# A change to a kernel

A Trainium2 kernel in raw Bass. Each change is traced through the code before it is run; then its result is given, and at the end why.

## The kernel

This version passes the check below. Parts that the changes do not touch are left out, as marked.

~~~python
from contextlib import ExitStack
import concourse.bass as bass
from concourse import mybir
F32 = mybir.dt.float32
F32R = mybir.dt.float32r
BF16 = mybir.dt.bfloat16
F16 = mybir.dt.float16
I32 = mybir.dt.int32
U32 = mybir.dt.uint32
ALU = mybir.AluOpType
ACT = mybir.ActivationFunctionType
AX = mybir.AxisListType
P = 128
B, N, C = 8, 1024, 128
T = N // P
# ... lines 16 to 20 left out
HALF = (12, 13)
E_MOE, H_MOE = 32, 32
NH, D, NE = 4, 32, 4
HC = E_MOE * H_MOE // P
NREL, TENC = 5, 64
NEG = -9000000000000000.0
BIG = 1.0e30
LOW = -3.0e38
EPS = 1e-5
EPS_FFN = 1e-8
SCALE = float(D) ** 0.5
SLOPE = 0.2
RSQRT_MAGIC = float(0x5F3759DF)
PAIRS = NE * NH // 2
HALF_N = N // 2
# ... lines 36 to 58 left out
def maps_jobs(slot):
# ... lines 60 to 72 left out
    for c in range(2):
        q, r = divmod(k - OT_AT[c], STEPS)
        if r == 0 and 0 <= q < PAIRS:
            jobs.append(("oT", q, c))
    for e in range(NE):
        if slot == MASK_AT(e) + 3:
            jobs += [("gT", e, c) for c in range(2)]
        if slot == MASK_AT(e) + 5:
            jobs.append(("gate", e))
    if s == Q_AT and p % 2 == 0 and p // 2 + 1 < NE:
# ... lines 83 to 89 stand in the diff
        for c in range(2):
            u.append((reader, (name, c), w_rd))
    def norm(which):
        for m in range(LN_UNITS):
            u.append(("dve", ("ln", which, m), 1.2 if m in (0, 1, LN_UNITS - 1) else 0.4))
# ... lines 95 to 107 left out
    for half in range(2):
        for c in range(HC):
            u.append(("pe", ("h", half, c), 1.1))
            if c >= 1:
                u.append(("act", ("h", half, c - 1), 0.1))
        u.append(("act", ("h", half, HC - 1), 0.6))
        for t in range(HT):
# ... lines 115 to 120 stand in the diff
        if 0 <= i - 2 < T:
            both_at = i - 2
            for c in range(2):
                u.append(("pe", ("pT", both_at, c), 0.5))
            for c in range(2):
                u.append(("act", ("pT", both_at, c), 0.6))
# ... lines 127 to 147 left out
def search_units():
    u = []
    for t in range(T + 1):
        if t < T:
            if t == 0:
# ... lines 153 to 159 stand in the diff
            u.append(("dve", ("idx", t), 0.4))
        if t >= 1:
# ... lines 162 to 167 stand in the diff
    if slot < len(PROJECTIONS):
        return ROOM_PROJECTIONS
    return ROOM_MAXES if slot < HEAD else 1.0 if slot < HEAD + ALL else ROOM_DRAIN
def lay(units, begin, end):
# ... lines 172 to 196 left out
MAPS_NO, MAPS_TAKEN = count_jobs([n for s in range(SLOTS_ALL) for n in maps_jobs(s)])
FIRST_NO, FIRST_TAKEN = count_jobs(dict.fromkeys(ring_job(n) for s in FIRST for e, n in s if e == "pe"))
MAPS_BUFS, FIRST_BUFS = 3, 2
# ... lines 200 to 208 left out
def build(nc, a, out):
    with ExitStack() as ctx:
        def sb(name, shape, dt=F32):
            return ctx.enter_context(nc.sbuf_tensor(name, shape, dt))
        def wb(name, shape, dt=F32):
            return work.enter_context(nc.sbuf_tensor(name, shape, dt))
# ... lines 215 to 220 stand in the diff
            return ap[bass.ds(start, n), :].rearrange("(t p) c -> p t c", p=P)
        ident = sb("ident", [P, P])
        identb = sb("identb", [P, P], BF16)
        ones = sb("ones", [1, P])
# ... lines 225 to 229 left out
        w_gnn = sb("w_gnn", [P, 2, C])
        b_gnn = sb("b_gnn", [1, C])
        w_route = sb("w_route", [P, E_MOE])
        b_route = sb("b_route", [1, E_MOE])
        w1 = sb("w1", [P, HC * P])
        b1 = sb("b1", [P, HC])
# ... lines 236 to 244 stand in the diff
        wq = sb("wq", [P, NE, P])
        wk = sb("wk", [P, P])
        wv = sb("wv", [P, P])
        w_gate = sb("w_gate", [P, NE, NH * NE])
# ... lines 249 to 262 left out
        adj_t = [wb(f"adj{i}", [P, N], I32) for i in range(2)]
        pri = [wb(f"pri{i}", [P, N], F16) for i in range(2)]
        top = wb("top", [P, T, 32])
        idx = wb("idx", [P, T, SLOTS], U32)
        feats = [wb(f"feats{i}", [P, HALF[i], C]) for i in range(2)]
# ... lines 268 to 274 stand in the diff
        lots = wb("lots", [1, 2])
        group_above = wb("group_above", [1, 6])
        group_slots = wb("group_slots", [1, 6])
        xn = wb("xn", [P, T, C])
        x1 = wb("x1", [P, T, C])
        xT = wb("xT", [P, N])
# ... lines 281 to 286 left out
        stats = wb("stats", [P, T, 6])
        mv = wb("mv", [P, T, 2])
        nv = wb("nv", [P, T * NH])
        ry = wb("ry", [P, T * NH])
        ra = wb("ra", [P, T * NH])
        rm2 = wb("rm2", [P, T, 2])
        rmax = wb("rmax", [P, T])
        rsum = wb("rsum", [P, T])
        rinv = wb("rinv", [P, T])
        adj2 = [wb(f"adj2_{i}", [P, N], I32) for i in range(2)]
# ... lines 297 to 299 left out
        scratch = wb("scratch", [P, 4, N])
        hid = scratch[:, :, :].rearrange("p n s -> p (n s)").rearrange("p (c s) -> p c s", c=HC)
        zt = [scratch[:, i, :] for i in range(2)]
# ... lines 303 to 318 left out
        gT = wb("gT", [P, N])
# ... lines 320 to 325 left out
        ring_m = [work.enter_context(nc.psum_tensor(f"ring_m{i}", [P, HALF_N], F32)) for i in range(MAPS_BUFS)]
        ring_f = [work.enter_context(nc.psum_tensor(f"ring_f{i}", [P, HALF_N], F32)) for i in range(FIRST_BUFS)]
# ... lines 328 to 330 left out
        def sem(name):
            s = ctx.enter_context(nc.semaphore(name))
            sems.append(s)
            return s
        w_in = sem("w_in")
        consts = sem("consts")
        act_step = sem("act_step")
        vec_m = sem("vec_m")
        vec_f = sem("vec_f")
        vec_s = sem("vec_s")
# ... lines 341 to 346 stand in the diff
        x_in = sem("x_in")
        m_ready = sem("m_ready")
        m_act = sem("m_act")
        m_vec = sem("m_vec")
# ... lines 351 to 353 left out
        xn_ready = sem("xn_ready")
        v_done = sem("v_done")
        oh_read = sem("oh_read")
        adj2_in = [sem(f"adj2_in{i}") for i in range(2)]
        edge_done = sem("edge_done")
        z_time = sem("z_time")
        z_leaky = sem("z_leaky")
        z_exp = sem("z_exp")
# ... lines 362 to 373 left out
        stored = sem("stored")
# ... lines 375 to 379 left out
        def first_taken(eng, name):
            eng.wait_ge(f_act if reader(name) == "act" else f_vec, FIRST_TAKEN[name])
        main_sems = list(sems)
        def clear(group=main_sems):
            nc.all_engine_barrier()
            nc.sync.sem_clear(range(group[0].num, group[0].num + len(group)))
            nc.all_engine_barrier()
        def chain(eng, signal):
            count = [0]
            def step(ins):
                count[0] += 1
                ins.then_inc(signal, 1)
                eng.wait_ge(signal, count[0])
            return step
# ... lines 394 to 402 left out
        def rsqrt(step, y, v, t, eps):
            step(nc.vector.tensor_scalar(v, v, eps, None, ALU.add))
            step(nc.vector.tensor_scalar(t.bitcast(I32), v.bitcast(I32), 1, None, ALU.logical_shift_right))
            step(nc.vector.tensor_scalar(y.bitcast(I32), t.bitcast(I32), -1.0, RSQRT_MAGIC, ALU.mult, ALU.add))
            step(nc.vector.tensor_scalar(v, v, -0.5, None, ALU.mult))
            for _ in range(3):
# ... lines 409 to 415 stand in the diff
                for dst, src in (
                    (w_gnn[:, :, :], a["L0_gnn_W"].rearrange("(k p) o -> p k o", p=P)),
                    (b_gnn[:, :], a["L0_gnn_b"]), (w_route[:, :], a["L0_ffn_router_w"]), (b_route[:, :], a["L0_ffn_router_b"]),
# ... lines 419 to 425 stand in the diff
                    (b_gate[:, :], a["L1_ffn_gate_b"].broadcast_to([P, NH * NE])),
                    (ln_g[:, :], a["L1_ffn_ln_g"].broadcast_to([P, D])), (ln_b[:, :], a["L1_ffn_ln_b"].broadcast_to([P, D])),
                    (fn_g[:, :], a["L1_ffn_fnorm_g"].broadcast_to([P, D])),
                    (fn_b[:, :], a["L1_ffn_fnorm_b"].broadcast_to([P, D])),
                    (w_fgate[:, :], a["L1_ffn_fgate_w"]),
                ):
                    sp.dma_start(dst, src).then_inc(w_in, 16)
                    loads.append(dst)
                sp.wait_ge(consts, 1)
                for n in range(NH):
# ... lines 436 to 442 left out
                    ):
                        sp.dma_start(dst, src).then_inc(w_in, 16)
# ... lines 445 to 447 left out
            def _(pool):
# ... lines 449 to 461 left out
                nc.gpsimd.iota(iota_e[:, :], [[1, E_MOE]], base=0, channel_multiplier=0,
                               allow_small_or_imprecise_dtypes=True).then_inc(consts, 1)
                pool.wait_ge(consts, 2)
# ... lines 465 to 471 left out
                nc.gpsimd.affine_select(out=spread[:, :, :], in_=spread[:, :, :], compare_op=ALU.not_equal, fill=BIG,
                                        base=0, pattern=[[-1, E_MOE], [0, H_MOE]], channel_multiplier=1).then_inc(consts, 1)
                pool.wait_ge(consts, 3)
            @block.vector
            def _(dve):
                step = chain(dve, vec_m)
                step(nc.vector.memset(ks[96:P, :, :].bitcast(F32), 0.0))
                step(nc.vector.memset(ks[96:98, :, :].bitcast(F32), 1.0))
                step(nc.vector.memset(group_above[:, :], float(SLOTS)))
                step(nc.vector.memset(group_slots[:, :], 0.0))
# ... lines 482 to 506 stand in the diff
            def _(dve):
                nc.vector.memset(zt[0][0:B, 0:C], 0.0).then_inc(v_done, 1)
            @block.sync
            def _(sp):
                sp.wait_ge(v_done, 1)
                sp.dma_start(table.rearrange("(b r) c -> b r c", b=B)[:, N, :], zt[0][0:B, 0:C]).then_inc(table_st, 16)
                sp.wait_ge(table_st, 16)
        clear()
        with nc.Fori(0, B // TABLE_GROUP) as group:
            with nc.Block() as block:
# ... lines 517 to 523 left out
                def _(sp):
                    for i in range(TABLE_GROUP):
                        sp.dma_start(raw[i], rows(x_d, group * (TABLE_GROUP * N) + i * N)).then_inc(raw_in[i], 16)
                    for i in range(TABLE_GROUP):
                        sp.wait_ge(v_done, i + 1)
                        sp.dma_start(rows(table, group * (TABLE_GROUP * TROWS) + i * TROWS), scaled[i]).then_inc(table_st, 16)
                    sp.wait_ge(table_st, 16 * TABLE_GROUP)
                @block.vector
                def _(dve):
                    step = chain(dve, vec_m)
                    for i in range(TABLE_GROUP):
                        dve.wait_ge(raw_in[i], 16)
                        for t in range(T):
                            last = nc.vector.bn_stats(many_stats[:, i * T + t, :], raw[i][:, t, :])
                    step(last)
                    for t in range(tiles):
                        last = nc.vector.bn_aggr(many_mv[:, t, :], many_stats[:, t, :])
                    step(last)
                    step(nc.vector.tensor_copy(nv[:, 0:tiles], many_mv[:, :, 1]))
                    rsqrt(step, ry[:, 0:tiles], nv[:, 0:tiles], ra[:, 0:tiles], EPS)
                    for i in range(TABLE_GROUP):
                        for t in range(T):
                            last = nc.vector.tensor_scalar(scaled[i][:, t, :], raw[i][:, t, :], many_mv[:, i * T + t, 0:1],
                                                           ry[:, i * T + t:i * T + t + 1], ALU.subtract, ALU.mult)
                        last.then_inc(v_done, 1)
            clear()
        def half_tiles(c):
            return range(HT * c, HT * (c + 1))
        def bank(c):
            return slice(c * HALF_N, (c + 1) * HALF_N)
        def cols(t):
            return slice(t * P, (t + 1) * P)
# ... lines 556 to 567 left out
        def body(maps, first, search, mixing):
            with nc.Block() as block:
# ... lines 570 to 577 left out
                def _(sp):
# ... lines 579 to 586 left out
                    for slot in range(SLOTS_ALL):
                        if mixing is not None and slot == MIX_STORE:
                            sp.wait_ge(mix_v, MIXED)
                            sp.dma_start(rows(mixed_d, mixing * N), mix).then_inc(mix_stored, 16)
                        for job in maps_jobs(slot - 1) if maps is not None and slot else []:
# ... lines 592 to 598 left out
                            if job == ("sxN", 1):
                                maps_taken(sp, job)
                                sp.dma_start(rows(sx_d, maps * N), sxn[:, :, :, :].rearrange("p t n d -> p t (n d)")).then_inc(stored, 16)
                        for kind, name in units(slot, "sp"):
                            if name[0] == "x":
                                if maps is not None:
                                    sp.wait_ge(x3_stored, 16)
                                sp.dma_start(x1[:, :, :], rows(x_d, first * N)).then_inc(x_in, 16)
                                if maps is not None:
                                    sp.wait_ge(m_ready, MAPS_NO[("x3T", 1)] + 1)
                                sp.dma_start(xn[:, :, :], rows(table, first * TROWS)).then_inc(x_in, 16)
                            if name[0] == "adj2":
                                i = name[1]
                                if i >= 2:
                                    sp.wait_ge(edge_done, i - 1)
# ... lines 614 to 632 stand in the diff
                        h = int(first_slot >= HALF[0])
                        for slot in range(first_slot, first_slot + slots):
                            nc.gpsimd.indirect_dma_start(feats[h][:, slot - h * HALF[0], :], None, table[:, :],
                                                         bass.IndirectOffsetOnAxis(ap=idx[:, t, slot:slot + 1], axis=0)).then_inc(got[h], 16)
# ... lines 637 to 648 left out
                    for slot in range(SLOTS_ALL):
                        if mixing is not None and slot == MIX_WEIGH:
                            pool.wait_ge(mix_v, WEIGHTED)
                            for e in (2, 3):
                                nc.gpsimd.tensor_tensor(expert(e), expert(e), gl[:, :, :, e:e + 1].broadcast_to([P, T, NH, D]), ALU.mult).then_inc(mix_p, 1)
                            pool.wait_ge(mix_p, 2)
                            nc.gpsimd.tensor_tensor(expert(2), expert(2), expert(3), ALU.add).then_inc(mix_p, 1)
# ... lines 656 to 663 left out
                def _(pe):
# ... lines 665 to 678 left out
                    def first_unit(name):
                        kind = name[0]
                        if kind in ("xn0T", "x1T", "x2T", "aggT"):
# ... lines 682 to 686 left out
                            src = agg if kind == "aggT" else xn
# ... lines 688 to 747 left out
                    def maps_job(name):
# ... lines 749 to 751 left out
                        elif kind in ("sxT", "k", "q"):
                            c = name[-1]
                            w, src = {"sxT": (w_hl[:, :], x3T), "k": (wk[:, :], sT), "q": (wq[:, name[1] % NE, :], sT)}[kind]
# ... lines 755 to 851 left out
                def _(act):
                    def first_unit(name):
                        kind = name[0]
                        src = dst = None
                        if kind in ("time", "exp"):
# ... lines 857 to 860 left out
                            else:
                                act.wait_ge(z_leaky, i + 1)
                                nc.scalar.activation(zt[i % 2], zt[i % 2], ACT.Exp, bias=rmax[:, i:i + 1],
                                                     accum_out=rsum[:, i:i + 1]).then_inc(z_exp, 1)
                            return
                        act.wait_ge(f_ready, FIRST_NO[name] + 1)
                        src = ring_f[FIRST_NO[name] % FIRST_BUFS]
# ... lines 868 to 880 left out
                    def maps_job(name):
                        kind = name[0]
                        act.wait_ge(m_ready, MAPS_NO[name] + 1)
                        src = ring_m[MAPS_NO[name] % MAPS_BUFS]
# ... lines 885 to 903 left out
                    for slot in range(SLOTS_ALL):
                        k = slot - HEAD
                        if mixing is not None and slot == MIX_EXP:
                            act.wait_ge(mix_v, SHIFTED)
                            nc.scalar.activation(gl[:, :, :, :], gl[:, :, :, :], ACT.Exp).then_inc(act_step, 1)
                        if maps is not None:
# ... lines 910 to 913 left out
                            if 0 <= k < ALL:
# ... lines 915 to 918 left out
                                nc.scalar.activation(probs[k % PROBS][:, 0:w], pc[k % 2][:, 0:w], ACT.Exp, scale=SCALE).then_inc(pr_ready, 1)
# ... lines 920 to 922 left out
                            if 0 <= k - LAG < ALL and (k - LAG) % STEPS in (STEPS_0 - 1, STEPS - 1):
                                p, c = (k - LAG) // STEPS, int((k - LAG) % STEPS == STEPS - 1)
                                act.wait_ge(av_done, k - LAG + 1)
                                if p == 0:
                                    act.wait_ge(m_ready, MAPS_NO[("sxN", 1)] + 1)
                                else:
# ... lines 929 to 935 stand in the diff
                    turn_m, did_m = steps(dve, vec_m)
                    turn_s, did_s = steps(dve, vec_s)
                    def norm_unit(which, m):
                        v, y, a1 = nv[:, 0:T], ry[:, 0:T], ra[:, 0:T]
                        turn_f()
# ... lines 941 to 964 left out
                        else:
                            if which < 2:
                                dve.wait_ge(f_ready, FIRST_NO[(("xn0T", 1), ("x1T", 1))[which]] + 1)
                            for t in range(T):
                                last = nc.vector.tensor_scalar(xn[:, t, :], x1[:, t, :], mv[:, t, 0:1], y[:, t:t + 1],
                                                               ALU.subtract, ALU.mult)
                            last.then_inc(xn_ready, 1)
                    def first_unit(name):
# ... lines 973 to 978 stand in the diff
                            src = ring_f[FIRST_NO[key] % FIRST_BUFS]
                        if kind in ("gnn", "y"):
                            c = name[1]
                            if kind == "gnn":
                                dve.wait_ge(x_in, 32)
                            mine = slice(HT * c, HT * (c + 1))
                            x1h = x1[:, mine, :].rearrange("p t c -> p (t c)")
                            nc.vector.scalar_tensor_tensor(x1h, src[:, :], 0.0, x1h, ALU.max, ALU.add).then_inc(f_vec, 1)
                        elif kind == "logit":
                            nc.vector.tensor_copy(logits[:, :, :].rearrange("p t e -> p (t e)"), src[:, 0:T * E_MOE]).then_inc(f_vec, 1)
# ... lines 989 to 1015 left out
                        elif kind == "mask":
                            i = name[1]
                            dve.wait_ge(adj2_in[i % 2], 16 * (i // 2 + 1))
                            nc.vector.tensor_scalar(edge[:, :], adj2[i % 2][:, :], 1.0, NEG, ALU.not_equal, ALU.mult).then_inc(edge_done, 1)
                        elif kind == "s":
                            _, i, c = name
                            if c == 0:
                                dve.wait_ge(edge_done, i + 1)
                                if i >= 2:
                                    first_taken(dve, ("pT", i - 2, 1))
                            nc.vector.tensor_tensor_reduce(out=zt[i % 2][:, bank(c)], in0=src[:, :], in1=edge[:, bank(c)], scale=1.0,
                                                           scalar=-3.4e38, op0=ALU.add, op1=ALU.max,
                                                           accum_out=rm2[:, i, c:c + 1]).then_inc(f_vec, 1)
                        elif kind == "rmax":
# ... lines 1030 to 1037 left out
                            else:
                                turn_f()
                                did_f(nc.vector.scalar_tensor_tensor(r1, r1, SLOPE, r1, ALU.mult, ALU.min))
                        elif kind == "leaky":
                            i = name[1]
                            dve.wait_ge(z_time, i + 1)
# ... lines 1044 to 1049 stand in the diff
                            nc.vector.scalar_tensor_tensor(x1[:, i, :], src[:, 0:P], rinv[:, i:i + 1], x1[:, i, :],
                                                           ALU.mult, ALU.add).then_inc(f_vec, 1)
                    limits = {}
                    def search_unit(name):
                        kind, t = name[0], name[1]
                        if kind == "pri":
# ... lines 1056 to 1061 left out
                            nc.vector.scalar_tensor_tensor(pri[0][:, :], adj_t[t % 2][:, :], 0.0, revj[:, :], ALU.not_equal, ALU.mult).then_inc(adj_free, 1)
                            dve.wait_ge(adj_free, t + 1)
# ... lines 1064 to 1076 left out
                        elif kind == "plan":
# ... lines 1078 to 1089 left out
                            limits[t] = (dve.value_load(plan_int[0:1, 3 * t:3 * t + 1], min_val=0, max_val=COUNTED),
                                         *(dve.value_load(plan_int[0:1, 3 * t + 1 + h:3 * t + 2 + h], min_val=0,
                                                          max_val=16 * B * T * HALF[h]) for h in range(2)))
# ... lines 1093 to 1107 left out
                        elif kind == "feats":
# ... lines 1109 to 1125 left out
                            else:
                                with dve.If(largest > GROUPS[3][0]):
                                    with dve.If(largest > GROUPS[4][0]):
                                        reduce_slots(part_max[:, :], HALF[1])
                                    with dve.Else():
# ... lines 1131 to 1136 stand in the diff
                            did_s(nc.vector.scalar_tensor_tensor(agg[:, t, :], agg[:, t, :], floor[:, t:t + 1], part_max[:, :],
                                                                 ALU.max, ALU.max))
                    def maps_job(name):
                        kind = name[0]
                        dve.wait_ge(m_ready, MAPS_NO[name] + 1)
                        src = ring_m[MAPS_NO[name] % MAPS_BUFS]
                        if kind in ("k", "q"):
# ... lines 1144 to 1149 left out
                            nc.vector.tensor_tensor(low[:, bank(c)], src[:, :], high[:, bank(c)].bitcast(F32), ALU.subtract).then_inc(m_vec, 1)
                        elif kind == "sxN":
                            nc.vector.tensor_scalar(pad[:, bank(name[1])], src[:, :], 0.0, None, ALU.not_equal)
                            nc.vector.tensor_copy(sxf[:, bank(name[1])], src[:, :]).then_inc(m_vec, 1)
                        elif kind == "max":
# ... lines 1155 to 1158 left out
                            nc.vector.tensor_reduce(mrow[:, g, i, c:c + 1], src[:, 0:w], AX.X, ALU.max).then_inc(m_vec, 1)
# ... lines 1160 to 1169 left out
                        elif kind == "gate":
                            g2 = gl[:, :, :, :].rearrange("p t n e -> p t (n e)")
                            add = b_gate[:, :].rearrange("p (o m) -> p o m", o=1).broadcast_to([P, T, NH * NE]) if name[1] == 0 else g2
# ... lines 1173 to 1190 left out
                    def mixing_step(m):
# ... lines 1192 to 1199 left out
                        elif m == 2:
                            dve.wait_ge(act_step, 1)
# ... lines 1202 to 1215 left out
                    for slot in range(SLOTS_ALL):
# ... lines 1217 to 1220 left out
                        for m in range(MIXED) if mixing is not None else []:
                            if MIX_AT[m] == slot:
                                mixing_step(m)
                        for layer, name in units(slot, "dve"):
# ... lines 1225 to 1241 stand in the diff
        clear()
        work.close()
        tile = [P, T, C]
        res = sb("res", tile)
# ... lines 1246 to 1273 left out
        with nc.Fori(0, B // GROUP) as group:
            with nc.Block() as block:
# ... lines 1276 to 1288 left out
                def _(sp):
                    for i in range(GROUP):
                        sp.dma_start(mixed[i][:, :, :], rows(mixed_d, group * (GROUP * N) + i * N)).then_inc(mixed_in[i], 16)
                    for i in range(GROUP):
                        sp.dma_start(xr[i][:, :, :], rows(x3_d, group * (GROUP * N) + i * N)).then_inc(xr_in[i], 16)
                    for i in range(GROUP):
                        after(sp, "final", i)
                        sp.dma_start(rows(out, group * (GROUP * N) + i * N), xr[i][:, :, :]).then_inc(out_stored, 16)
                    sp.wait_ge(out_stored, 16 * GROUP)
                @block.tensor
                def _(pe):
                    for name, i in stages("pe"):
                        dst = opened(pe, name, i)
                        if name == "turn1" or name == "turn2":
                            src = hn[i] if name == "turn1" else centred[i]
                            after(pe, "bias1" if name == "turn1" else "bias2", i)
                            for t in range(T):
                                last = nc.tensor.transpose(dst[:, t * P:(t + 1) * P], src[:, t, :], ident[:, :])
                        elif name == "fc1":
                            after(pe, "copy1", i)
                            for c in range(2):
                                cs = slice(c * HALF_N, (c + 1) * HALF_N)
                                last = nc.tensor.matmul(dst[:, cs], w_fc1[:, :], fT[i][:, cs], start=True, stop=True)
                        elif name == "fc2":
                            after(pe, "mask1", i)
                            for t in range(T):
                                ts = slice(t * P, (t + 1) * P)
                                nc.tensor.matmul(dst[:, ts], h1[i][:, ts], w_fc2[:, :], start=True, stop=False)
                                last = nc.tensor.matmul(dst[:, ts], ones[:, :], b_fc2[:, :], start=False, stop=True)
                        else:
                            after(pe, "copy2", i)
                            for t in range(T):
                                last = nc.tensor.matmul(dst[:, t * NH:(t + 1) * NH], fT[i][:, t * P:(t + 1) * P], w_fgate[:, :], start=True, stop=True)
                        last.then_inc(done[name], 1)
                @block.scalar
                def _(act):
                    for name, i in stages("act"):
                        if name in ("square1", "square2"):
                            after(act, "centre1" if name == "square1" else "centre2", i)
                            ins = nc.scalar.activation(squares[i][:, :, :], centred[i][:, :, :], ACT.Square)
                        elif name in ("copy1", "copy2"):
                            turn = "turn1" if name == "copy1" else "turn2"
                            after(act, turn, i)
                            ins = nc.scalar.activation(fT[i][:, :], filled(turn, i)[:, :], ACT.Copy)
                        elif name == "relu":
                            after(act, "fc1", i)
                            ins = nc.scalar.activation(h1[i][:, :], filled("fc1", i)[:, :], ACT.Relu, bias=b_fc1[:, 0:1])
                        else:
                            after(act, "shift", i)
                            ins = nc.scalar.activation(pm[i][:, :], pm[i][:, :], ACT.Exp)
                        ins.then_inc(done[name], 1)
                @block.gpsimd
                def _(pool):
                    for name, i in stages("pool"):
                        if name == "resid":
                            pool.wait_ge(mixed_in[i], 16)
                            ins = nc.gpsimd.tensor_tensor(mixed[i][:, :, :], mixed[i][:, :, :], res[:, :, :], ALU.add)
                        elif name in ("gain1", "gain2"):
                            k = name[-1]
                            after(pool, "centre" + k, i)
                            after(pool, "square" + k, i)
                            c3 = heads(centred[i][:, :, :])
                            ins = nc.gpsimd.tensor_tensor(c3, c3, each_row(ln_g if k == "1" else fn_g), ALU.mult)
                        elif name in ("bias1", "bias2"):
                            k = name[-1]
                            after(pool, "scale" + k, i)
                            ins = nc.gpsimd.tensor_tensor(heads((hn if k == "1" else centred)[i][:, :, :]), heads(centred[i][:, :, :]),
                                                          each_row(ln_b if k == "1" else fn_b), ALU.add)
                        elif name == "skip":
                            after(pool, "mask2", i)
                            ins = nc.gpsimd.tensor_tensor(mixed[i][:, :, :], mixed[i][:, :, :], hn[i][:, :, :], ALU.add)
                        else:
                            after(pool, "weigh", i)
                            pool.wait_ge(xr_in[i], 16)
                            ins = nc.gpsimd.tensor_tensor(xr[i][:, :, :], xr[i][:, :, :], centred[i][:, :, :], ALU.add)
                        ins.then_inc(done[name], 1)
# ... lines 1365 to 1450 left out
~~~

## The check

Each version is built for the chip and then run in the instruction-level simulator with its race detector on. The run must end, and the outputs must be finite and agree with the reference within bounds. A version can fail by a data race, a semaphore race, a deadlock, NaN or inf, wrong values, a read of memory that it has not written, or a refusal by the build. The simulator fills memory that was never written with NaN and refuses most reads of bytes that still belong to an earlier tile.

## Change 1, to the kernel above

~~~diff
--- before.py
+++ after.py
@@ -83,7 +83,7 @@
         jobs += [("q", p // 2 + 1, c) for c in range(2)]
     return jobs
 def first_units(with_maps):
-    u = [("sp", ("x",), 3.0)]
+    u = [("sp", ("x",), 3.0), ("dve", ("flag",), 0.1)]
     def both(name, reader, w_pe, w_rd):
         for c in range(2):
             u.append(("pe", (name, c), w_pe))
@@ -115,6 +115,7 @@
             u.append(("pe", ("y", half, t), 2.0))
         u.append(("dve", ("y", half), 0.6))
     norm(1)
+    u.append(("sp", ("x2",), 0.0))
     both("x2T", "act", 0.5, 0.6)
     u.append(("dve", ("q2T",), 0.6))
     for i in range(T + 3):
@@ -153,7 +154,7 @@
                 u += [("sp", ("adj", 0), 0.0), ("sp", ("adj", 1), 0.0)]
             elif t + 1 < T:
                 u.append(("sp", ("adj", t + 1), 0.0))
-            u.append(("dve", ("pri", t), 1.1))
+            u += [("dve", ("pri", t), 1.1), ("act", ("others", t), 0.3)]
             u += [("dve", ("top", t, 0), 1.1), ("dve", ("rest", t, 0), 1.1), ("dve", ("top", t, 1), 1.1)]
             u += [("dve", ("degrees", t), 0.3), ("sp", ("degrees", t), 4.0), ("dve", ("plan", t), 1.0)]
             u.append(("dve", ("more", t), 3.3 if t == 0 else 0.3))
@@ -162,6 +163,9 @@
             u += [("dve", ("feats", t - 1, 0), 1.5), ("dve", ("feats", t - 1, 1), 0.3), ("dve", ("agg", t - 1), 0.3)]
         if t < T:
             u.append(("pool", ("gather", t), 0.0))
+        if t == T - 1:
+            u += [("dve", ("beyond", t), 0.1), ("sp", ("beyond", t), 1.0)]
+    u.append(("dve", ("flag", T - 1), 0.2))
     return u
 ROOM_PROJECTIONS, ROOM_MAXES, ROOM_DRAIN = 2.0, 1.0, 0.5
 def room(slot):
@@ -215,6 +219,8 @@
         table = nc.dram_tensor("table", [B * TROWS, C], F32).ap()
         mixed_d = nc.dram_tensor("mixed_d", [B * N, C], F32).ap()
         sx_d = nc.dram_tensor("sx_d", [B * N, C], F32).ap()
+        x2_d = nc.dram_tensor("x2_d", [B * N, C], F32).ap()
+        x3_rel = nc.dram_tensor("x3_rel", [N, C], F32).ap()
         x3_d = nc.dram_tensor("x3_d", [B * N, C], F32).ap()
         x_d, adj_d = a["x"], a["adj"]
         def rows(ap, start, n=N):
@@ -236,9 +242,9 @@
         w2 = sb("w2", [P, HC, C])
         b2 = sb("b2", [E_MOE, C])
         a_rel = sb("a_rel", [P, NREL])
-        t_rel = sb("t_rel", [P, TENC])
+        minus_half = sb("minus_half", [P, 1])
         time_w = sb("time_w", [P, TENC])
-        e_time = sb("e_time", [P, 1])
+        e_time = sb("e_time", [P, NREL])
         w_hl = sb("w_hl", [P, P])
         b_hl_col = sb("b_hl_col", [P, 1])
         b_hl_row = sb("b_hl_row", [1, P])
@@ -268,7 +274,12 @@
         part_max = wb("part_max", [P, C])
         found = wb("found", [P, COUNTED])
         degree = wb("degree", [P, T])
+        others = wb("others", [P, T])
+        beyond = wb("beyond", [P, 1])
+        flag_next = wb("flag_next", [1, 1])
+        flag_now = wb("flag_now", [1, 1], U32)
         degree_row = wb("degree_row", [1, P])
+        beyond_row = degree_row
         plan = wb("plan", [1, 3])
         plan_int = wb("plan_int", [1, 3 * T], U32)
         taken = wb("taken", [1, 6])
@@ -341,6 +352,10 @@
         adj_in = [sem(f"adj_in{i}") for i in range(2)]
         adj_free = sem("adj_free")
         degrees_ready = sem("degrees_ready")
+        others_ready = sem("others_ready")
+        beyond_ready = sem("beyond_ready")
+        beyond_in = sem("beyond_in")
+        x2_stored = sem("x2_stored")
         row_in = sem("row_in")
         idx_ready = sem("idx_ready")
         feats_free = sem("feats_free")
@@ -409,7 +424,20 @@
                 step(nc.vector.tensor_tensor(t, y, y, ALU.mult))
                 step(nc.vector.tensor_tensor(t, t, v, ALU.mult))
                 step(nc.vector.scalar_tensor_tensor(y, t, 1.5, y, ALU.add, ALU.mult))
+        def layernorm(step, dst, src):
+            for t in range(T):
+                last = nc.vector.bn_stats(stats[:, t, :], src[:, t, :])
+            step(last)
+            for t in range(T):
+                last = nc.vector.bn_aggr(mv[:, t, :], stats[:, t, :])
+            step(last)
+            step(nc.vector.tensor_copy(nv[:, 0:T], mv[:, :, 1]))
+            rsqrt(step, ry[:, 0:T], nv[:, 0:T], ra[:, 0:T], EPS)
+            for t in range(T):
+                last = nc.vector.tensor_scalar(dst[:, t, :], src[:, t, :], mv[:, t, 0:1], ry[:, t:t + 1], ALU.subtract, ALU.mult)
+            return last
         loads = []
+        t_rel, times = (scratch[:, 2 + i, 0:NREL * TENC] for i in range(2))
         with nc.Block() as block:
             @block.sync
             def _(sp):
@@ -419,7 +447,7 @@
                     (w1[:, :], a["L0_ffn_W1"]), (b1[:, :], a["L0_ffn_b1"]),
                     (w2[:, :, :], a["L0_ffn_W2"].rearrange("(c p) d -> p c d", p=P)), (b2[:, :], a["L0_ffn_b2"]),
                     (a_rel[:, :], a["L1_gnn_a_rel"]),
-                    (t_rel[:, :], a["L1_gnn_t_rel"][0:1, :].broadcast_to([P, TENC])),
+                    (t_rel, a["L1_gnn_t_rel"].rearrange("(o r) t -> o (r t)", o=1).broadcast_to([P, NREL * TENC])),
                     (time_w[:, :], a["L1_gnn_time_w"].broadcast_to([P, TENC])),
                     (w_hl[:, :], a["L1_ffn_hl_w"]), (b_hl_col[:, :], a["L1_ffn_hl_b"].rearrange("o p -> p o")),
                     (b_hl_row[:, :], a["L1_ffn_hl_b"]),
@@ -482,25 +510,28 @@
                 for g, (above, slots) in enumerate(GROUPS):
                     step(nc.vector.memset(group_above[:, g:g + 1], float(above)))
                     step(nc.vector.memset(group_slots[:, g:g + 1], 16.0 * slots))
+                step(nc.vector.memset(minus_half[:, :], -0.5))
                 step(nc.vector.memset(plan[:, :], 0.0))
                 dve.wait_ge(w_in, 16 * len(loads))
-                w, k, r = (zt[0][:, m * TENC:(m + 1) * TENC] for m in range(3))
-                step(nc.vector.tensor_scalar(k, time_w[:, :], 0.15915494309189535, 0.25, ALU.mult, ALU.add))
+                w, k, r = (zt[0][:, m * NREL * TENC:(m + 1) * NREL * TENC] for m in range(3))
+                for rel in range(NREL):
+                    step(nc.vector.tensor_scalar(times[:, rel * TENC:(rel + 1) * TENC], time_w[:, :], rel + 1.0, None, ALU.mult))
+                step(nc.vector.tensor_scalar(k, times, 0.15915494309189535, 0.25, ALU.mult, ALU.add))
                 step(nc.vector.tensor_scalar(k, k, 12582912.0, None, ALU.add))
                 step(nc.vector.tensor_scalar(k, k, -12582912.0, None, ALU.add))
-                step(nc.vector.scalar_tensor_tensor(r, k, -6.28125, time_w[:, :], ALU.mult, ALU.add))
+                step(nc.vector.scalar_tensor_tensor(r, k, -6.28125, times, ALU.mult, ALU.add))
                 step(nc.vector.scalar_tensor_tensor(r, k, -0.0019350051879882812, r, ALU.mult, ALU.add))
                 step(nc.vector.scalar_tensor_tensor(r, k, -3.0199159819567e-07, r, ALU.mult, ALU.add))
                 step(nc.vector.tensor_scalar(r, r, 1.5707963267948966, None, ALU.add))
                 step(nc.vector.tensor_scalar(r, r, 3.1415925, -3.1415925, ALU.min, ALU.max))
                 nc.vector.tensor_copy(w, r).then_inc(v_done, 1)
                 dve.wait_ge(act_step, 1)
-                step(nc.vector.tensor_tensor(w, k, t_rel[:, :], ALU.mult))
-                step(nc.vector.tensor_reduce(e_time[:, :], w, AX.X, ALU.add))
+                step(nc.vector.tensor_tensor(w, k, t_rel, ALU.mult))
+                step(nc.vector.tensor_reduce(e_time[:, :], w.rearrange("p (r t) -> p r t", r=NREL), AX.X, ALU.add))
             @block.scalar
             def _(act):
                 act.wait_ge(v_done, 1)
-                nc.scalar.activation(zt[0][:, TENC:2 * TENC], zt[0][:, 0:TENC], ACT.Sin).then_inc(act_step, 1)
+                nc.scalar.activation(zt[0][:, NREL * TENC:2 * NREL * TENC], zt[0][:, 0:NREL * TENC], ACT.Sin).then_inc(act_step, 1)
         clear()
         with nc.Block() as block:
             @block.vector
@@ -614,19 +645,27 @@
                                 elif i == 0:
                                     sp.wait_ge(f_ready, FIRST_NO[("y", 1)] + 1)
                                 sp.dma_start(adj2[i % 2][:, :], adj_d[bass.ds(first * N + i * P, P), :]).then_inc(adj2_in[i % 2], 16)
+                            if name[0] == "x2":
+                                first_taken(sp, ("y", 1))
+                                sp.dma_start(rows(x2_d, first * N), x1[:, :, :]).then_inc(x2_stored, 16)
+                            if name[0] == "beyond":
+                                sp.wait_ge(beyond_ready, 1)
+                                sp.dma_start(beyond_row[0:1, :], beyond[:, :]).then_inc(beyond_in, 16)
                             if name[0] == "degrees":
                                 sp.wait_ge(degrees_ready, name[1] + 1)
                                 sp.dma_start(degree_row[0:1, :], degree[:, name[1]:name[1] + 1]).then_inc(row_in, 16)
                             if name[0] == "adj":
                                 t = name[1]
                                 if t >= 2:
-                                    sp.wait_ge(adj_free, t - 1)
+                                    sp.wait_ge(others_ready, t - 1)
                                 sp.dma_start(adj_t[t % 2][:, :], adj_d[bass.ds(search * N + t * P, P), :]).then_inc(adj_in[t % 2], 16)
                     if maps is not None:
                         sp.wait_ge(x3_stored, 16)
                         sp.wait_ge(stored, 16)
                     if mixing is not None:
                         sp.wait_ge(mix_stored, 16)
+                    if first is not None:
+                        sp.wait_ge(x2_stored, 16)
                 @block.gpsimd
                 def _(pool):
                     def gather(t, first_slot, slots):
@@ -929,7 +968,13 @@
                                     act.wait_ge(m_ready, MAPS_NO[("oT", p - 1, c)] + 1)
                                 nc.scalar.activation(osb[:, c, :], acc[:, :], ACT.Copy).then_inc(o_out, 1)
                         for _, name in units(slot, "act"):
-                            first_unit(name)
+                            if name[0] == "others":
+                                t = name[1]
+                                act.wait_ge(adj_free, t + 1)
+                                nc.scalar.activation(adj_t[t % 2][:, :].bitcast(F32), adj_t[t % 2][:, :], ACT.Square, bias=minus_half[:, 0:1],
+                                                     accum_out=others[:, t:t + 1]).then_inc(others_ready, 1)
+                            else:
+                                first_unit(name)
                 @block.vector
                 def _(dve):
                     turn_f, did_f = steps(dve, vec_f)
@@ -973,6 +1018,10 @@
                         kind = name[0]
                         if kind == "ln":
                             return norm_unit(name[1], name[2])
+                        if kind == "flag":
+                            did_f(nc.vector.tensor_copy(flag_now[0:1, :], flag_next[0:1, :]))
+                            turn_f()
+                            return None
                         key = name[:2] if kind == "y" else name
                         if key in FIRST_NO:
                             dve.wait_ge(f_ready, FIRST_NO[key] + 1)
@@ -1044,6 +1093,8 @@
                             nc.vector.scalar_tensor_tensor(zt[i % 2], zt[i % 2], SLOPE, zt[i % 2], ALU.mult, ALU.max).then_inc(z_leaky, 1)
                         elif kind == "pv":
                             i = name[1]
+                            if i == 0:
+                                dve.wait_ge(x2_stored, 16)
                             turn_f()
                             did_f(nc.vector.reciprocal(rinv[:, i:i + 1], rsum[:, i:i + 1]))
                             turn_f()
@@ -1131,6 +1182,15 @@
                                         reduce_slots(part_max[:, :], GROUPS[3][1])
                                 with dve.Else():
                                     nc.vector.memset(part_max[:, :], LOW).then_inc(feats_free, 1)
+                        elif kind == "beyond":
+                            dve.wait_ge(others_ready, T)
+                            nc.vector.tensor_reduce(beyond[:, :], others[:, :], AX.X, ALU.max).then_inc(beyond_ready, 1)
+                        elif kind == "flag":
+                            dve.wait_ge(beyond_in, 16)
+                            turn_s()
+                            did_s(nc.vector.tensor_reduce(flag_next[0:1, :], beyond_row[0:1, :], AX.X, ALU.max))
+                            turn_s()
+                            did_s(nc.vector.tensor_scalar(flag_next[0:1, :], flag_next[0:1, :], N / 4 + 1.0, None, ALU.is_gt))
                         elif kind == "agg":
                             turn_s()
                             dve.wait_ge(feats_free, 2 * t + 2)
@@ -1225,17 +1285,125 @@
                             (first_unit if layer == "first" else search_unit)(name)
                         for name in mine[len(soon):]:
                             maps_job(name)
+        def relations(batch):
+            flag = nc.values_load(flag_now[0:1, 0:1], min_val=0, max_val=1)
+            z, valid, part, pT = (scratch[:, i, :] for i in range(4))
+            h_tile, q_tile, x2_tile, x3_tile = (gT[:, cols(i)] for i in range(4))
+            with nc.If(flag > 0):
+                with nc.Block() as block:
+                    @block.sync
+                    def _(sp):
+                        sp.dma_start(x1[:, :, :], rows(x2_d, batch * N)).then_inc(x_in, 16)
+                    @block.vector
+                    def _(dve):
+                        dve.wait_ge(x_in, 16)
+                        layernorm(chain(dve, vec_m), xn, x1).then_inc(xn_ready, 1)
+                    @block.tensor
+                    def _(pe):
+                        pe.wait_ge(xn_ready, 1)
+                        for c in range(2):
+                            for k, t in enumerate(half_tiles(c)):
+                                last = nc.tensor.transpose(ring_m[c][:, cols(k)], xn[:, t, :], ident[:, :])
+                            last.then_inc(m_ready, 1)
+                    @block.scalar
+                    def _(act):
+                        for c in range(2):
+                            act.wait_ge(m_ready, c + 1)
+                            nc.scalar.activation(xT[:, bank(c)], ring_m[c][:, :], ACT.Copy).then_inc(act_step, 1)
+                clear()
+                with nc.Fori(0, T) as i:
+                    with nc.Block() as block:
+                        @block.sync
+                        def _(sp):
+                            sp.dma_start(adj2[0][:, :], adj_d[bass.ds(batch * N + i * P, P), :]).then_inc(adj2_in[0], 16)
+                            sp.dma_start(h_tile, xT[:, bass.ds(i * P, P)]).then_inc(x_in, 16)
+                            sp.dma_start(x2_tile, x2_d[bass.ds(batch * N + i * P, P), :]).then_inc(x_in, 16)
+                            sp.wait_ge(v_done, NREL + 2)
+                            sp.dma_start(x3_rel[bass.ds(i * P, P), :], x3_tile).then_inc(stored, 16)
+                            sp.wait_ge(stored, 16)
+                        @block.vector
+                        def _(dve):
+                            step = chain(dve, vec_m)
+                            step(nc.vector.memset(z, 0.0))
+                            step(nc.vector.memset(valid, 0.0))
+                            dve.wait_ge(adj2_in[0], 16)
+                            dve.wait_ge(x_in, 32)
+                            for r in range(NREL):
+                                if r:
+                                    dve.wait_ge(m_ready, r)
+                                nc.vector.tensor_scalar(q_tile, h_tile, a_rel[:, r:r + 1], None, ALU.mult).then_inc(v_done, 1)
+                                dve.wait_ge(act_step, r + 1)
+                                step(nc.vector.scalar_tensor_tensor(part, adj2[0][:, :], float(r + 1), part, ALU.is_equal, ALU.mult))
+                                step(nc.vector.tensor_tensor(z, z, part, ALU.add))
+                                step(nc.vector.tensor_scalar(part, adj2[0][:, :], float(r + 1), None, ALU.is_equal))
+                                nc.vector.tensor_tensor(valid, valid, part, ALU.add).then_inc(edge_done, 1)
+                                dve.wait_ge(edge_done, r + 1)
+                            step(nc.vector.scalar_tensor_tensor(z, z, SLOPE, z, ALU.mult, ALU.max))
+                            step(nc.vector.tensor_scalar(valid, valid, -1.0, -NEG, ALU.add, ALU.mult))
+                            step(nc.vector.tensor_tensor(z, z, valid, ALU.add))
+                            step(nc.vector.tensor_reduce(rmax[:, 0:1], z, AX.X, ALU.max))
+                            nc.vector.tensor_scalar(rmax[:, 0:1], rmax[:, 0:1], -1.0, None, ALU.mult).then_inc(v_done, 1)
+                            dve.wait_ge(z_exp, 1)
+                            step(nc.vector.reciprocal(rinv[:, 0:1], rsum[:, 0:1]))
+                            dve.wait_ge(m_ready, NREL + 3)
+                            nc.vector.scalar_tensor_tensor(x3_tile, ring_m[2][:, 0:P], rinv[:, 0:1], x2_tile, ALU.mult, ALU.add).then_inc(v_done, 1)
+                        @block.tensor
+                        def _(pe):
+                            for r in range(NREL):
+                                pe.wait_ge(v_done, r + 1)
+                                if r:
+                                    pe.wait_ge(act_step, r)
+                                for c in range(2):
+                                    last = nc.tensor.matmul(ring_m[c][:, :], q_tile, xT[:, bank(c)], start=True, stop=True)
+                                last.then_inc(m_ready, 1)
+                            pe.wait_ge(z_exp, 1)
+                            for c in range(2):
+                                for k, j in enumerate(half_tiles(c)):
+                                    last = nc.tensor.transpose(ring_m[c][:, cols(k)], z[:, cols(j)], ident[:, :])
+                                last.then_inc(m_ready, 1)
+                            pe.wait_ge(act_step, NREL + 2)
+                            for j in range(T):
+                                last = nc.tensor.matmul(ring_m[2][:, 0:P], pT[:, cols(j)], xn[:, j, :], start=(j == 0), stop=(j == T - 1))
+                            last.then_inc(m_ready, 1)
+                        @block.scalar
+                        def _(act):
+                            for r in range(NREL):
+                                act.wait_ge(m_ready, r + 1)
+                                if r:
+                                    act.wait_ge(edge_done, r)
+                                nc.scalar.activation(part[:, bank(0)], ring_m[0][:, :], ACT.Identity, bias=e_time[:, r:r + 1])
+                                nc.scalar.activation(part[:, bank(1)], ring_m[1][:, :], ACT.Identity, bias=e_time[:, r:r + 1]).then_inc(act_step, 1)
+                            act.wait_ge(v_done, NREL + 1)
+                            nc.scalar.activation(z, z, ACT.Exp, bias=rmax[:, 0:1], accum_out=rsum[:, 0:1]).then_inc(z_exp, 1)
+                            for c in range(2):
+                                act.wait_ge(m_ready, NREL + 1 + c)
+                                nc.scalar.activation(pT[:, bank(c)], ring_m[c][:, :], ACT.Copy).then_inc(act_step, 1)
+                    clear()
+                with nc.Block() as block:
+                    @block.sync
+                    def _(sp):
+                        sp.dma_start(x1[:, :, :], rows(x3_rel, 0)).then_inc(x_in, 16)
+                    @block.vector
+                    def _(dve):
+                        dve.wait_ge(x_in, 16)
+                        layernorm(chain(dve, vec_m), xn, x1).then_inc(xn_ready, 1)
+                        dve.wait_ge(xn_ready, 1)
+                clear()
         body(None, None, 0, None)
         clear()
         body(None, 0, 1, None)
         clear()
+        relations(0)
         body(0, 1, 2, None)
         clear()
+        relations(1)
         with nc.Fori(1, B - 2) as b:
             body(b, b + 1, b + 2, b - 1)
             clear()
+            relations(b + 1)
         body(B - 2, B - 1, None, B - 3)
         clear()
+        relations(B - 1)
         body(B - 1, None, None, B - 2)
         clear()
         body(None, None, None, B - 1)
~~~

### Trace

1. Hunks in diff order.
   - `first_units` gains DVE `("flag",)` and SP `("x2",)`.
   - `search_units` gains ACT `others`, DVE and SP `beyond`, and DVE `("flag", T-1)`.
   - New DRAM `x2_d`, `x3_rel`. `e_time` grows to [P, 5], `minus_half` is [P, 1], and `t_rel` leaves its own tensor.
   - New `others`, `beyond`, `flag_next`, `flag_now`; `beyond_row` aliases `degree_row`.
   - New semaphores `others_ready`, `beyond_ready`, `beyond_in`, `x2_stored`.
   - `layernorm` helper; `t_rel` and `times` become slices of `scratch` 2 and 3; the setup trigonometry covers 320 columns.
   - SP stores x2 and the `beyond` row; the adj load waits `others_ready`; SP has an end wait on `x2_stored`.
   - ACT gets `others`. DVE gets the flag copy, a `pv` wait and `beyond`/`flag` units.
   - `relations(batch)` runs under `nc.If`, called after each body that has a `first`.

2. Setup columns. `w, k, r` are zt[0] columns 0:320, 320:640 and 640:960, inside N = 1024. `t_rel` is scratch[:, 2, 0:320] and `times` is scratch[:, 3, 0:320], disjoint from zt[0] = scratch 0. DVE waits `w_in` at `16 * len(loads)` before reading `t_rel` and `time_w`. `times` is filled by five `step` calls, each waited. Sin reads 0:320 and writes 320:640, which is `k`; DVE then waits `act_step` 1. The reduce views w as [P, 5, 64] and gives [P, 5]. Column 0 has multiplier 1.0, so it equals the old value. The source view needs five rows of 64 in `L1_gnn_t_rel`; `NREL` agrees, but the shape is not printed.

3. Is `e_time` still a legal bias in the ordinary `time` unit? That reader is among the omitted lines 857-860. If it is sliced `0:1` it is right. Nothing printed decides, so no fault is claimed.

4. Space. Removed are 256 bytes per partition of `t_rel`. Added are 4 (`minus_half`), 16 (`e_time`), 32 (`others`), 4 (`beyond`) and 4 + 4 (flags). The total shrinks. The four new semaphores precede `main_sems = list(sems)`, so `clear` covers them.

5. `others` and the adj buffers. For t = 0: `pri` reads adj_t[0] and increments `adj_free` to 1. ACT waits `adj_free` 1, squares (adj - 0.5) in place as fp32, and increments `others_ready` to 1. The load for t = 2 waits `others_ready` 1, t = 3 waits 2, and t = 7 waits 6, which is `others` 5, the last user of adj_t[1]. So the overwrite follows the ACT write. The int32 input and fp32 output share element size and address. `minus_half` was written before an earlier barrier. A 0/1 row sums to 256.0 exactly; one entry of 2 gives 258. The threshold 257 separates them.

6. Can `others` close a cycle? ACT `others` t needs DVE `pri` t, listed just before it. SP `adj` t+1 needs `others` t-1, an earlier trip. DVE `beyond` needs eight `others`, all listed earlier. `lay` is omitted, but the dependencies all point backward in the list. SP `beyond` waits for the DVE reduce before it, and DVE `flag` waits `beyond_in` 16 after SP's unit. No cycle shows.

7. Does the `beyond` DMA overwrite `degree_row` while `plan` 7 still reads it? `beyond` is later on DVE than `plan` 7, whose results pass through `value_load`, so the row has been consumed before `beyond_ready` rises. The previous `degrees` DMA landed before `plan` through `row_in`. `flag` reduces [1, 128] to [1, 1] with `turn_s`/`did_s` around each step.

8. Flag hand-over by batch. body(None, None, 0) leaves flag_next for batch 0. body(None, 0, 1) first copies it to flag_now, then its search rewrites flag_next for 1. The copy is followed by `turn_f()`, which orders it ahead of the late rewrite. In the loop, b = 1 tests batch 2, whose search ran in body(0, 1, 2). The last call, B - 1 = 7, was searched at b = 5. All match. fp32 1.0 or 0.0 copies to U32 1 or 0.

9. x2. SP waits for `("y", 1)` to be taken, so x1 holds both halves of x2, then stores. `norm(1)` only reads x1. The first writer afterwards is `pv` 0, which waits `x2_stored` 16. The end wait repeats 16. Each body clears, and each body with `first` stores once: one store, value 16.

10. Is the flag 1 in the check? The version before treats only adj == 1 as an edge in `mask` and passes, which suggests adj of 0 and 1. The branch must then build and is skipped.

11. Inside the branch, for build legality and in case it runs: matmuls read fp32 `q_tile` and xT and write one 512-column bank each. No DMA or Pool touches PSUM. For r = 0, `v_done` 1, `m_ready` 1, `act_step` 1; for r = 4, 5, 5, 5. The max gives `v_done` 6, transposes `m_ready` 6 and 7, copies `act_step` 7 = NREL + 2, the product `m_ready` 8 = NREL + 3, and `v_done` 7 = NREL + 2 for SP. `part` is rewritten by ACT only after `edge_done` r. Bank reuse follows `act_step` r, and the transposes follow `z_exp`, itself after all Identity reads. The counts balance. x1 and xn are rebuilt from x3, as the next body's maps need.

12. Reads of `flag_now`. All engines run `values_load(flag_now...)` after `clear()`. When the flag is 0 there is no `clear` before the next body, where DVE's early `flag` unit writes `flag_now`. Could Pool's load still be pending? DVE may first follow SP and PE through `adj_in` and `m_ready`, but no printed semaphore from Pool precedes that write. Any ordering would have to come from entering `nc.If`/`nc.Block` or from how register loads are tracked, and the Trainium skill does not say. The load comes straight after a barrier, while the flag unit is listed behind `x` of weight 3.0, so stale data is unlikely. It remains the riskiest access.

13. Weighing. Batch indices, counters, buffer reuse and space all close. The open points are the unfenced `flag_now` rewrite, a possible race, and the unseen `e_time` bias slice. Neither is certain. The forecast is a narrow pass. The riskiest access is the DVE copy into `flag_now`, closed for its values by the `clear()` before each load and only weakly for its rewrite. If it fails, a data race there comes first.

Verdict before the run: it passes the check (chance of passing: 57 in 100).

### Result

The version failed with a data race.

~~~text
RaceCondition: Single-core race (core 0)
WRITE(flag_now) without proper synchronization with prior op READ(flag_now) which is Activation_sequencer instruction #140, but this WRITE is only synchronized with Activation_sequencer instructions through #138.
Prior Instruction I-4976 : ACT TensorLoad out=[R[Activation_tmp_load_flag_now_4974]] in=[dt.uint32@flag_now_set:[[1, 1], [1, 1]]] 
Current Instruction I-9640 : DVE TensorCopy wait:S[adj_free]>=1 out=[dt.uint32@flag_now_set:[[1, 1], [1, 1]]] in=[dt.float32@flag_next_set:[[1, 1], [1, 1]]]  update:S[vec_f]++1
~~~

## Trying a fix

Step 12 found this fault. I-4976, instruction #140, is ACT's load of `flag_now` in `relations`; I-9640 is DVE's `flag` copy in a later body, ordered only through #138. A barrier right after `values_load` covers every engine's load at every call.

~~~diff
--- before.py
+++ after.py
@@ -1288,4 +1288,5 @@
         def relations(batch):
             flag = nc.values_load(flag_now[0:1, 0:1], min_val=0, max_val=1)
+            nc.all_engine_barrier()
             z, valid, part, pT = (scratch[:, i, :] for i in range(4))
             h_tile, q_tile, x2_tile, x3_tile = (gT[:, cols(i)] for i in range(4))
~~~

Every engine reaches the new barrier after its own load, so the next body's copy into `flag_now` follows all of them whether or not the branch is taken. No counter of `main_sems` and no space total changes, and all engines meet the barrier outside the `nc.If`. The remaining risk is a fault that the race hid in the first body with maps, first, and search together, or a branch that runs after all. A pass is likely. Chance of passing: 84 in 100.

The patched version passed the check.

The run confirms that a barrier between the loads of `flag_now` and the next `body` removes the reported race; the patched version was not run on a chip. The patch cures the fault and keeps the whole change. It gives up overlap: no engine starts the branch test or the next `body` until all have loaded. The pass does not show whether the code inside `nc.If(flag > 0)` ran, so its counts are not proven.

## Why change 1 failed

The deciding rule is that a barrier orders a read before a later write only when it stands between the two. It comes from the message and from the Trainium skill's architecture page: engines run independently, and unsynchronised access to the same memory is a real hazard. Before the change no word in SBUF steered a branch between two bodies, and the `clear()` after each body separated its accesses from those of the next. The change put a read after that `clear()`, and where the branch is skipped after `relations(0)` nothing orders ACT's read before the copy in `body(0, 1, 2, None)`. On a chip a late ACT could load the next batch's flag and take the other branch. With equal flags no value would change, and how often ACT would be that late was not measured.

The trace in hindsight. Step 12 found the right word and the right rewrite, then let them go. It said "stale data is unlikely" because `x` has weight 3.0 and the load follows a barrier. A barrier before a read does not order that read before a later write, and a weight in the unit list is no semaphore. It also asked only about Pool; ACT was the engine reported, and each loading engine needed its own check.

Step 13 then called the access closed "only weakly" and still forecast a pass. Step 8 checked which batch's value is copied and ordered the copy against the rewrite of `flag_next`, but not against the other engines' reads of `flag_now`.

To carry over. When a word loaded into several engines' registers steers a branch and is later rewritten, find a barrier or wait after the load of every engine other than the one that rewrites it and before the rewrite, on every path, the one where the branch is skipped included. A barrier before the load orders only the earlier write.
